# Rescheduling of the output projections, residual adds and stores around the second batch of an LSTM graph kernel

A Trainium2 kernel in raw Bass, reviewed for correctness before it was run.

## The reference

~~~python
import numpy as np
import jax
import jax.numpy as jnp
def _softmax(x, axis=-1):
    return jax.nn.softmax(x, axis=axis)
def _gelu(x):
    return jax.nn.gelu(x, approximate=True)
def _silu(x):
    return jax.nn.silu(x)
def _sigmoid(x):
    return jax.nn.sigmoid(x)
def _layernorm(x, axis=-1, eps=1e-05):
    m = jnp.mean(x, axis=axis, keepdims=True)
    v = jnp.var(x, axis=axis, keepdims=True)
    return (x - m) / jnp.sqrt(v + eps)
def _scatter_add(tgt, idx, src, axis=0):
    return tgt.at[idx].add(src)
def _segment_sum(src, seg, n):
    return jax.ops.segment_sum(src, seg, n)
kernel_name = 'mk_gnn_preln_d1_gnn_r8_b2b481'
def setup_inputs(seed: int=0):
    np.random.seed(seed)
    _w = jnp.asarray
    def _rec_inputs():
        import jax
        import jax.numpy as jnp
        _gk = jax.random.key(seed)
        x = -0.000202 + 1 * jax.random.normal(jax.random.fold_in(_gk, 1), (6250, 128), jnp.float32)
        src = jax.random.randint(jax.random.fold_in(_gk, 2), (200000,), 0, 6250, jnp.int32)
        dst = jnp.minimum((6250 * jax.random.uniform(jax.random.fold_in(_gk, 3), (200000,)) ** 2.0).astype(jnp.int32), 49999)
        _o = jnp.argsort(dst, stable=True)
        src = src[_o]
        dst = dst[_o]
        return (x, src, dst)
    x, src, dst = _rec_inputs()
    def _L0_gnn_setup():
        import jax, jax.numpy as jnp
        import numpy as np
        N = 6250
        DEG = 16
        DIM = 128
        H = 128
        def _lstm_last(seq, w_ih, w_hh, b):
            n = seq.shape[0]
            h_dim = w_hh.shape[1]
            h0 = jnp.zeros((n, h_dim), seq.dtype)
            def step(carry, x_t):
                h, c = carry
                gates = x_t @ w_ih.T + h @ w_hh.T + b
                i, f, g, o = jnp.split(gates, 4, axis=-1)
                c = jax.nn.sigmoid(f) * c + jax.nn.sigmoid(i) * jnp.tanh(g)
                h = jax.nn.sigmoid(o) * jnp.tanh(c)
                return ((h, c), None)
            (h, _), _ = jax.lax.scan(step, (h0, h0), jnp.swapaxes(seq, 0, 1))
            return h
        key = jax.random.key(seed)
        ks = jax.random.split(key, 8)
        x = jax.random.normal(ks[0], (N, DIM), dtype=jnp.float32)
        row = jnp.repeat(jnp.arange(N), DEG)
        col = jax.random.randint(ks[1], (N * DEG,), 0, N)
        edge_index = jnp.stack([row, col]).astype(jnp.int32)
        s = 1.0 / np.sqrt(H)
        w_ih = jax.random.uniform(ks[2], (4 * H, DIM), jnp.float32, -s, s)
        w_hh = jax.random.uniform(ks[3], (4 * H, H), jnp.float32, -s, s)
        b_ih = jax.random.uniform(ks[4], (4 * H,), jnp.float32, -s, s)
        b_hh = jax.random.uniform(ks[5], (4 * H,), jnp.float32, -s, s)
        w_lin = jax.random.uniform(ks[6], (H, H), jnp.float32, -s, s)
        b_lin = jax.random.uniform(ks[7], (H,), jnp.float32, -s, s)
        return {'x': x, 'edge_index': edge_index, 'w_ih': w_ih, 'w_hh': w_hh, 'b_ih': b_ih, 'b_hh': b_hh, 'w_lin': w_lin, 'b_lin': b_lin}
    _L0_gnn_all = _L0_gnn_setup()
    _L0_gnn_in = {k: v for k, v in _L0_gnn_all.items() if k in ('w_ih', 'w_hh', 'b_ih', 'b_hh', 'w_lin', 'b_lin')}
    del _L0_gnn_all
    return {'x': x, 'src': src, 'dst': dst, 'L0_gnn_w_ih': _L0_gnn_in['w_ih'], 'L0_gnn_w_hh': _L0_gnn_in['w_hh'], 'L0_gnn_b_ih': _L0_gnn_in['b_ih'], 'L0_gnn_b_hh': _L0_gnn_in['b_hh'], 'L0_gnn_w_lin': _L0_gnn_in['w_lin'], 'L0_gnn_b_lin': _L0_gnn_in['b_lin']}
def reference(x, src, dst, L0_gnn_w_ih, L0_gnn_w_hh, L0_gnn_b_ih, L0_gnn_b_hh, L0_gnn_w_lin, L0_gnn_b_lin):
    import jax
    import jax.numpy as jnp
    def _L0_gnn_ref(x, edge_index, w_ih, w_hh, b_ih, b_hh, w_lin, b_lin):
        import jax, jax.numpy as jnp
        import numpy as np
        N = 6250
        DEG = 16
        DIM = 128
        H = 128
        def _lstm_last(seq, w_ih, w_hh, b):
            n = seq.shape[0]
            h_dim = w_hh.shape[1]
            h0 = jnp.zeros((n, h_dim), seq.dtype)
            def step(carry, x_t):
                h, c = carry
                gates = x_t @ w_ih.T + h @ w_hh.T + b
                i, f, g, o = jnp.split(gates, 4, axis=-1)
                c = jax.nn.sigmoid(f) * c + jax.nn.sigmoid(i) * jnp.tanh(g)
                h = jax.nn.sigmoid(o) * jnp.tanh(c)
                return ((h, c), None)
            (h, _), _ = jax.lax.scan(step, (h0, h0), jnp.swapaxes(seq, 0, 1))
            return h
        n, d = x.shape
        deg = edge_index.shape[1] // n
        col = edge_index[1]
        seq = x[col].reshape(n, deg, d)
        h_last = _lstm_last(seq, w_ih, w_hh, b_ih + b_hh)
        return h_last @ w_lin.T + b_lin
    edge_index = jnp.stack([src, dst])
    h = jnp.maximum(_layernorm(x, axis=-1), 0.0)
    x = x + _L0_gnn_ref(h, edge_index, L0_gnn_w_ih, L0_gnn_w_hh, L0_gnn_b_ih, L0_gnn_b_hh, L0_gnn_w_lin, L0_gnn_b_lin)
    return x
_drawn_inputs = setup_inputs
def setup_inputs(seed=0):
    import zlib
    import numpy as np
    out = dict(_drawn_inputs(seed))
    spreads = {}
    factors = {'L0_gnn_b_ih': 3.97, 'L0_gnn_b_hh': 4.097}
    for name, (base, spread) in spreads.items():
        noise = np.random.default_rng([zlib.crc32(name.encode()), seed]).standard_normal(out[name].shape)
        drawn = base * np.exp(spread * noise) if base else spread * noise
        out[name] = jnp.asarray(drawn.astype(out[name].dtype))
    for name, factor in factors.items():
        out[name] = (out[name] * factor).astype(out[name].dtype)
    return out
~~~

## The kernel before

This version passed the check below.

~~~python
from contextlib import ExitStack
import concourse.bass as bass
from concourse import mybir
F32 = mybir.dt.float32
F32R = mybir.dt.float32r
I32 = mybir.dt.int32
U32 = mybir.dt.uint32
ALU = mybir.AluOpType
ACT = mybir.ActivationFunctionType
P = 128
EPS = 1e-5
FORGET, INPUT, OUTPUT, CAND = range(4)
class Batch:
    def __init__(self, groups, tail_group, n_steps, before):
        self.groups, self.tail_group, self.before = groups, tail_group, before
        self.width = len(groups)
        self.groups_before = sum(b.width for b in before)
        self.full_width = sum(g != tail_group for g in groups)
        self.body = 2 * self.width
        self.passes = n_steps // 2
        past = [(b.width, b.full_width) for b in before]
        self.unit0 = n_steps * sum(w for w, _ in past)
        self.full0 = n_steps * sum(f for _, f in past)
        self.recurrent0 = (n_steps - 1) * sum(w for w, _ in past)
        self.split0 = (n_steps - 1) * sum(f for _, f in past)
    def group(self, k):
        return self.groups[k % self.width]
    def is_tail(self, k):
        return self.group(k) == self.tail_group
    def first_step(self, i, k):
        return isinstance(i, int) and i == 0 and k < self.width
    def last_step(self, i, k):
        return isinstance(i, int) and i == self.passes - 1 and k >= self.width
    def _full(self, k):
        return self.full_width * (k // self.width) + sum(g != self.tail_group for g in self.groups[:k % self.width])
    def units(self, i, k):
        return self.unit0 + self.body * i + k
    def fulls(self, i, k):
        return self.full0 + 2 * self.full_width * i + self._full(k)
    def recurrents(self, i, k):
        return self.recurrent0 + self.body * i + k - self.width
    def splits(self, i, k):
        return self.split0 + 2 * self.full_width * i + self._full(k)
def lstm_gnn(nc, x, steps, w_ih_t, w_hh_t, b_ih, b_hh, w_lin_t, b_lin, out):
    n_nodes, dim = x.shape
    n_steps, _, n_tiles = steps.shape
    hid = w_hh_t.shape[0]
    gates = 4 * hid
    assert dim == P and hid == P and n_tiles == -(-n_nodes // P)
    full_tiles = n_nodes // P
    tail = n_nodes - full_tiles * P
    assert tail > 0 and full_tiles % 4 == 0 and n_steps % 2 == 0 and n_steps >= 6
    TPG = 4
    W = TPG * P
    BIG = full_tiles // TPG
    GROUPS = BIG + 1
    SLOTS = 6
    half = BIG // 2
    first_half = Batch(list(range(half)), BIG, n_steps, [])
    mid = half + half // 2
    second_half = Batch([*range(half, mid), BIG, *range(mid, BIG)], BIG, n_steps, [first_half])
    batches = [first_half, second_half]
    for b in batches:
        assert 2 * b.full_width % SLOTS == 0 and b.full0 % SLOTS == 0 and b.unit0 % 2 == 0
        assert not b.is_tail(0) and not b.is_tail(b.body - 1)
    FIRST = half * TPG
    assert half == SLOTS and mid < BIG and BIG == 2 * half
    n_units = n_steps * GROUPS
    table = nc.dram_tensor("gate_table", (n_nodes, gates), F32, kind="Internal").ap()
    with ExitStack() as ctx:
        def sb(name, shape, dt=F32):
            return ctx.enter_context(nc.sbuf_tensor(name, shape, dt))
        def sem(name):
            return ctx.enter_context(nc.semaphore(name))
        x_sb = sb("x_sb", [P, n_tiles, dim])
        ident = sb("ident", [P, P])
        w_ih_sb = sb("w_ih_sb", [P, gates])
        w_hh_sb = sb("w_hh_sb", [P, gates])
        w_hh_hi = sb("w_hh_hi", [P, gates], F32R)
        w_hh_lo = sb("w_hh_lo", [P, gates], F32R)
        w_lin_sb = sb("w_lin_sb", [P, dim])
        bias2 = sb("bias2", [2, gates])
        ones2 = sb("ones2", [2, P])
        b_lin_row = sb("b_lin_row", [1, dim])
        bias_all = sb("bias_all", [P, gates])
        b_lin_all = sb("b_lin_all", [P, dim])
        bias_cols = sb("bias_cols", [P, 4])
        stats = sb("stats", [P, n_tiles + FIRST, 6])
        moments = sb("moments", [P, n_tiles + FIRST, 2])
        var_eps, root, inv_root, newton, scale, shift = (
            sb(name, [P, n_tiles + FIRST]) for name in ("var_eps", "root", "inv_root", "newton", "scale", "shift"))
        normed = sb("normed", [P, 2, dim])
        feat = sb("feat", [P, 2, P])
        step_idx = sb("step_idx", [P, 2, n_tiles], I32)
        rows = sb("rows", [P, SLOTS, TPG, gates])
        table_rows = rows[:, 0, :, :]
        tail_rows = sb("tail_rows", [P, 2, gates])
        cell = sb("cell", [P, GROUPS + 2, W])
        first_x = cell[:, half:BIG, :].rearrange("p g (j d) -> p (g j) d", d=dim)
        h_hi = sb("h_hi", [P, BIG, W], F32R)
        h_lo = sb("h_lo", [P, BIG, W], F32R)
        sig = sb("sig", [P, 2, 3, W])
        prod = sb("prod", [P, 2, 2, W])
        first_feat = prod[:, :, 0, :]
        tanh_c = sb("tanh_c", [P, 2, W])
        h_full = sb("h_full", [P, 2, W])
        h_tail = sb("h_tail", [P, tail])
        ps = ctx.enter_context(nc.psum_tensor("ps", [P, 8, 512], F32))
        x_loaded = [sem(f"x_loaded{k}") for k in range(5)]
        weights_loaded = sem("weights_loaded")
        biases_loaded = sem("biases_loaded")
        idx_loaded = [sem(f"idx_loaded{s}") for s in range(2)]
        ones_set = sem("ones_set")
        ident_set = sem("ident_set")
        bias_summed = sem("bias_summed")
        bias_copied = sem("bias_copied")
        stats_done = sem("stats_done")
        moments_done = sem("moments_done")
        root_step = sem("root_step")
        sqrt_done = sem("sqrt_done")
        scales_ready = sem("scales_ready")
        w_split = sem("w_split")
        tile_normed = sem("tile_normed")
        tile_transposed = sem("tile_transposed")
        feat_ready = sem("feat_ready")
        table_summed = sem("table_summed")
        table_row_ready = sem("table_row_ready")
        table_stored = [sem(f"table_stored{k}") for k in range(4)]
        residual_ready = sem("residual_ready")
        first_landed = [sem(f"first_landed{k}") for k in range(2)]
        first_normed = sem("first_normed")
        first_transposed = sem("first_transposed")
        first_feat_ready = sem("first_feat_ready")
        rows_landed = [sem(f"rows_landed{k}") for k in range(SLOTS)]
        tail_landed = [sem(f"tail_landed{s}") for s in range(2)]
        rows_used = sem("rows_used")
        tail_used = sem("tail_used")
        gathers_cleared = sem("gathers_cleared")
        cand_summed = sem("cand_summed")
        gates_summed = sem("gates_summed")
        cand_active = sem("cand_active")
        gates_active = sem("gates_active")
        products_done = sem("products_done")
        cell_ready = sem("cell_ready")
        tanh_c_ready = sem("tanh_c_ready")
        h_computed = sem("h_computed")
        h_hi_ready = sem("h_hi_ready")
        h_lo_ready = sem("h_lo_ready")
        projected = sem("projected")
        out_ready = sem("out_ready")
        out_stored = sem("out_stored")
        def width(g):
            return W if g < BIG else tail
        def wait_from_one(eng, s, value):
            if not isinstance(value, int) or value > 0:
                eng.wait_ge(s, value)
        def passes(eng, body):
            for b in batches:
                body(b, 0)
                with eng.Fori(1, b.passes - 1) as i:
                    body(b, i)
                body(b, b.passes - 1)
        def next_unit(b, i, k):
            if k + 1 < b.body:
                return b, i, k + 1
            if not (isinstance(i, int) and i == b.passes - 1):
                return b, i + 1, 0
            return (batches[1], 0, 0) if b is batches[0] else None
        def split_before(b, i, k):
            if k == 0:
                return None if isinstance(i, int) and i == 0 else (b, i - 1, b.body - 1)
            return None if b.is_tail(k - 1) or b.last_step(i, k - 1) else (b, i, k - 1)
        CHUNKS = 4
        CHUNK = full_tiles // CHUNKS
        ROOT_OPS = 6
        assert CHUNK == 12 and CHUNK % 4 == 0
        block = ctx.enter_context(nc.Block())
        @block.sync
        def _(sp):
            xv = x[0:full_tiles * P, :].rearrange("(n p) d -> p n d", p=P)
            for c in range(CHUNKS):
                t0 = c * CHUNK
                sp.dma_start(x_sb[:, t0:t0 + CHUNK, :], xv[:, t0:t0 + CHUNK, :]).then_inc(x_loaded[c], 16)
                if c == 0:
                    sp.dma_start(step_idx[:, 0, :], steps[0:1, :, :].rearrange("a p n -> p (a n)")
                                 ).then_inc(idx_loaded[0], 16)
                    sp.dma_start(x_sb[0:tail, full_tiles, :], x[full_tiles * P:n_nodes, :]
                                 ).then_inc(x_loaded[CHUNKS], 16)
            def store_tile(t, k, n):
                sp.wait_ge(table_row_ready, t + 1)
                sp.dma_start(table[bass.ds(t * P, n), :], table_rows[0:n, k, :]).then_inc(table_stored[k], 16)
            with sp.Fori(0, full_tiles // 4) as c:
                for k in range(4):
                    store_tile(4 * c + k, k, P)
            store_tile(full_tiles, 0, tail)
            def load_steps(b, i):
                for s in range(2):
                    if isinstance(i, int) and i == 0 and s == 0 and not b.before:
                        continue
                    wait_from_one(sp, rows_used, b.fulls(i, b.width * s) - b.full_width)
                    if b.tail_group in b.groups:
                        wait_from_one(sp, tail_used, 2 * i + s - 1)
                    t = 2 * i + s
                    sp.dma_start(step_idx[:, s, :], steps[bass.ds(t, 1), :, :].rearrange("a p n -> p (a n)")
                                 ).then_inc(idx_loaded[s], 16)
            def store_results(b):
                for k, g in enumerate(b.groups):
                    sp.wait_ge(out_ready, b.groups_before + k + 1)
                    n0, t0 = g * W, g * TPG
                    if g < BIG:
                        sp.dma_start(out[n0:n0 + W, :].rearrange("(n p) d -> p n d", p=P), x_sb[:, t0:t0 + TPG, :]
                                     ).then_inc(out_stored, 16)
                    else:
                        sp.dma_start(out[n0:n_nodes, :], x_sb[0:tail, full_tiles, :]).then_inc(out_stored, 16)
            def loads_and_stores(b, i):
                load_steps(b, i)
                if b.before and isinstance(i, int) and i == b.passes - 1:
                    store_results(first_half)
            passes(sp, loads_and_stores)
            store_results(second_half)
            sp.wait_ge(out_stored, 16 * GROUPS)
        @block.gpsimd
        def _(pool):
            pool.memset(ident[:, :], 0.0).then_inc(ident_set, 1)
            pool.wait_ge(ident_set, 1)
            pool.affine_select(out=ident[:, :], in_=ident[:, :], compare_op=ALU.not_equal, fill=1.0,
                               base=0, pattern=[[-1, P]], channel_multiplier=1).then_inc(ident_set, 1)
            pool.wait_ge(idx_loaded[0], 16)
            pool.sem_inc(gathers_cleared, 1)
            for f in range(FIRST):
                pool.indirect_dma_start(
                    first_x[:, f, :], None, x,
                    bass.IndirectOffsetOnAxis(ap=step_idx[:, 0, f:f + 1].bitcast(U32), axis=0),
                ).then_inc(first_landed[f // CHUNK], 16)
            for f in range(FIRST):
                if f % CHUNK == 0:
                    pool.wait_ge(scales_ready, CHUNKS + f // CHUNK + 1)
                col = n_tiles + f
                nc.gpsimd.tensor_scalar(first_x[:, f, :], first_x[:, f, :], scale[:, col:col + 1],
                                        shift[:, col:col + 1], ALU.mult, ALU.add).then_inc(first_normed, 1)
            for k in range(4):
                pool.wait_ge(table_stored[k], 16 * len(range(k, n_tiles, 4)))
            def gather(b, i):
                for k in range(b.body):
                    g, s = b.group(k), k // b.width
                    if not b.before and b.first_step(i, k):
                        continue
                    if k % b.width == 0:
                        pool.wait_ge(idx_loaded[s], 16 * (b.passes * len(b.before) + i + 1))
                        pool.sem_inc(gathers_cleared, 1)
                    if b.is_tail(k):
                        wait_from_one(pool, tail_used, 2 * i + s - 1)
                        pool.sem_inc(gathers_cleared, 1)
                        pool.indirect_dma_start(
                            tail_rows[0:tail, s, :], None, table,
                            bass.IndirectOffsetOnAxis(
                                ap=step_idx[0:tail, s, full_tiles:full_tiles + 1].bitcast(U32), axis=0),
                        ).then_inc(tail_landed[s], 16)
                        continue
                    slot = b.fulls(0, k) % SLOTS
                    if b.before or not isinstance(i, int) or i > 0:
                        pool.wait_ge(rows_used, b.fulls(i, k) - SLOTS + 1)
                    pool.sem_inc(gathers_cleared, 1)
                    for j in range(TPG):
                        pool.indirect_dma_start(
                            rows[:, slot, j, :], None, table,
                            bass.IndirectOffsetOnAxis(
                                ap=step_idx[:, s, g * TPG + j:g * TPG + j + 1].bitcast(U32), axis=0),
                        ).then_inc(rows_landed[slot], 16)
            passes(pool, gather)
        @block.tensor
        def _(pe):
            pe.wait_ge(ones_set, 1)
            pe.wait_ge(biases_loaded, 48)
            nc.tensor.matmul(ps[:, 0, :], ones2[:, :], bias2[:, :], start=True, stop=True)
            nc.tensor.matmul(ps[:, 1, 0:dim], ones2[0:1, :], b_lin_row[:, :], start=True, stop=True)
            for q in range(4):
                last = nc.tensor.matmul(ps[:, 1, dim + q:dim + q + 1], bias2[:, q * hid:(q + 1) * hid],
                                        ones2[:, 0:1], start=False, stop=True, skip_group_check=True)
            last.then_inc(bias_summed, 1)
            def transpose_tile(t, b, n):
                pe.wait_ge(tile_normed, t + 1)
                wait_from_one(pe, feat_ready, t - 1)
                nc.tensor.transpose(ps[:, 2 + b, 0:n], normed[0:n, b, :], ident[0:n, 0:n]
                                    ).then_inc(tile_transposed, 1)
            def table_tile(t, k, n):
                pe.wait_ge(feat_ready, t + 1)
                wait_from_one(pe, table_row_ready, t - 3)
                nc.tensor.matmul(ps[0:n, 4 + k, :], feat[:, k % 2, 0:n], w_ih_sb[:, :], start=True, stop=True
                                 ).then_inc(table_summed, 1)
            def four_tiles(c):
                last = isinstance(c, int) and c == full_tiles // 4 - 1
                for k in range(4):
                    transpose_tile(4 * c + k + 1, (k + 1) % 2, tail if last and k == 3 else P)
                    table_tile(4 * c + k, k, P)
            pe.wait_ge(ident_set, 2)
            pe.wait_ge(weights_loaded, 48)
            transpose_tile(0, 0, P)
            four_tiles(0)
            with pe.Fori(1, full_tiles // 4 - 1) as c:
                four_tiles(c)
            four_tiles(full_tiles // 4 - 1)
            table_tile(full_tiles, 0, tail)
            def transpose_first(k):
                pe.wait_ge(first_normed, TPG * (k + 1))
                if k == 0:
                    pe.wait_ge(bias_copied, 1)
                elif k == 1:
                    pe.wait_ge(table_row_ready, n_tiles)
                else:
                    pe.wait_ge(first_feat_ready, k - 1)
                for j in range(TPG):
                    last = nc.tensor.transpose(ps[:, 4 * (k % 2) + FORGET, j * P:(j + 1) * P],
                                               first_x[:, TPG * k + j, :], ident[:, :])
                last.then_inc(first_transposed, 1)
            def first_products(k):
                base = 4 * (k % 2)
                pe.wait_ge(first_feat_ready, k + 1)
                if k == 0:
                    pe.wait_ge(feat_ready, n_tiles)
                wait_from_one(pe, cand_active, k - 1)
                nc.tensor.matmul(ps[:, base + CAND, :], w_ih_sb[:, CAND * hid:(CAND + 1) * hid],
                                 first_feat[:, k % 2, :], start=True, stop=True).then_inc(cand_summed, 1)
                wait_from_one(pe, gates_active, k - 1)
                for q in (INPUT, OUTPUT):
                    last = nc.tensor.matmul(ps[:, base + q, :], w_ih_sb[:, q * hid:(q + 1) * hid],
                                            first_feat[:, k % 2, :], start=True, stop=True)
                last.then_inc(rows_used, 1)
            def project(b, k, bank):
                g = b.groups[k]
                pe.wait_ge(h_computed, b.units(b.passes - 1, b.width + k) + 1)
                for j in range(TPG if g < BIG else 1):
                    m = P if g < BIG else tail
                    last = nc.tensor.matmul(ps[0:m, bank, j * dim:(j + 1) * dim], cell[:, g, j * P:j * P + m],
                                            w_lin_sb[:, :], start=(j == 0), stop=True, skip_group_check=True)
                last.then_inc(projected, 1)
            def gate_sums(b, i):
                for k in range(b.body):
                    if not b.before and b.first_step(i, k):
                        continue
                    g, s = b.group(k), k // b.width
                    is_tail, first_step = b.is_tail(k), b.first_step(i, k)
                    base, n = 4 * (k % 2), width(g)
                    unit = b.units(i, k)
                    wait_from_one(pe, cand_active, unit - 1)
                    slot = b.fulls(0, k) % SLOTS
                    if is_tail:
                        pe.wait_ge(tail_landed[s], 16 * (i + 1))
                        tiles = [(tail_rows[0:tail, s, :], tail)]
                    else:
                        uses = b.full0 // SLOTS + 2 * b.full_width // SLOTS * i + (b.fulls(0, k) - b.full0) // SLOTS
                        pe.wait_ge(rows_landed[slot], 16 * TPG * uses)
                        tiles = [(rows[:, slot, j, :], P) for j in range(TPG)]
                    for q in (CAND, INPUT, OUTPUT, FORGET):
                        if q == INPUT:
                            wait_from_one(pe, gates_active, unit - 1)
                        if q == FORGET and first_step:
                            continue
                        if q == FORGET and b.before and isinstance(i, int) and i == 0 and k < b.width + 2:
                            pe.wait_ge(out_ready, half - (b.width + 1 - k))
                        for j, (src, m) in enumerate(tiles):
                            last = nc.tensor.matmul(ps[:, base + q, j * P:j * P + m], src[:, q * hid:(q + 1) * hid],
                                                    ident[0:m, 0:m], start=(j == 0), stop=first_step,
                                                    is_transpose=True, skip_group_check=True)
                        if first_step and q == CAND:
                            last.then_inc(cand_summed, 1)
                    last.then_inc(tail_used if is_tail else rows_used, 1)
                    if first_step:
                        if 1 <= k <= half:
                            wait_from_one(pe, out_ready, k - 2)
                            project(first_half, k - 1, base + FORGET)
                        continue
                    if is_tail:
                        pe.wait_ge(h_computed, unit - b.width + 1)
                        for q in (CAND, FORGET, INPUT, OUTPUT):
                            last = nc.tensor.matmul(ps[:, base + q, 0:n], w_hh_sb[:, q * hid:(q + 1) * hid],
                                                    h_tail[:, :], start=False, stop=True, skip_group_check=True)
                            if q == CAND:
                                last.then_inc(cand_summed, 1)
                        last.then_inc(gates_summed, 1)
                        continue
                    pe.wait_ge(h_lo_ready, b.splits(i, k) - b.full_width + 1)
                    for q in (CAND, FORGET, INPUT, OUTPUT):
                        acc = ps[:, base + q, 0:n]
                        hi = w_hh_hi[:, q * hid:(q + 1) * hid]
                        lo = w_hh_lo[:, q * hid:(q + 1) * hid]
                        nc.tensor.matmul(acc, hi, h_hi[:, g, 0:n], start=False, stop=False, skip_group_check=True)
                        nc.tensor.matmul(acc, hi, h_lo[:, g, 0:n], start=False, stop=False, skip_group_check=True)
                        last = nc.tensor.matmul(acc, lo, h_hi[:, g, 0:n], start=False, stop=True,
                                                skip_group_check=True)
                        if q == CAND:
                            last.then_inc(cand_summed, 1)
                    last.then_inc(gates_summed, 1)
            transpose_first(0)
            for k in range(half):
                if k + 1 < half:
                    transpose_first(k + 1)
                first_products(k)
            pe.wait_ge(w_split, 2)
            passes(pe, gate_sums)
            for k in range(second_half.width):
                pe.wait_ge(gates_active, n_units - 1 if k < 4 else n_units)
                project(second_half, k, k)
        @block.scalar
        def _(act):
            act.dma_start(w_ih_sb[:, :], w_ih_t).then_inc(weights_loaded, 16)
            act.dma_start(bias2[0:1, :], b_ih.rearrange("(a n) -> a n", a=1)).then_inc(biases_loaded, 16)
            act.dma_start(bias2[1:2, :], b_hh.rearrange("(a n) -> a n", a=1)).then_inc(biases_loaded, 16)
            act.dma_start(b_lin_row[:, :], b_lin.rearrange("(a n) -> a n", a=1)).then_inc(biases_loaded, 16)
            act.dma_start(w_hh_sb[:, :], w_hh_t).then_inc(weights_loaded, 16)
            act.dma_start(w_lin_sb[:, :], w_lin_t).then_inc(weights_loaded, 16)
            def take_roots(chunk, cols):
                act.wait_ge(root_step, ROOT_OPS * chunk + 1)
                nc.scalar.activation(root[:, cols], var_eps[:, cols], ACT.Sqrt).then_inc(sqrt_done, 1)
            def norm_tile(t, b, n, chunk):
                act.wait_ge(scales_ready, chunk + 1)
                wait_from_one(act, tile_transposed, t - 1)
                col = 0 if n == tail else t + 1
                nc.scalar.activation(normed[0:n, b, :], x_sb[0:n, bass.ds(t, 1), :].rearrange("p a d -> p (a d)"),
                                     ACT.Identity, bias=shift[0:n, bass.ds(col, 1)],
                                     scale=scale[0:n, bass.ds(col, 1)]).then_inc(tile_normed, 1)
            def relu_tile(t, b, n):
                act.wait_ge(tile_transposed, t + 1)
                nc.scalar.activation(feat[:, b, 0:n], ps[:, 2 + b, 0:n], ACT.Relu).then_inc(feat_ready, 1)
            def feature_chunk(c):
                last = c == CHUNKS - 1
                for k in range(CHUNK):
                    t = CHUNK * c + k
                    relu_tile(t, k % 2, P)
                    if not (last and k == CHUNK - 1):
                        tail_next = last and k == CHUNK - 2
                        norm_tile(t + 2, k % 2, tail if tail_next else P,
                                  0 if tail_next else c + (k + 2) // CHUNK)
                    if c == 0 and k == 1:
                        take_roots(1, slice(CHUNK + 1, 2 * CHUNK + 1))
                    if k == 8:
                        take_roots(c + 2, slice(CHUNK * (c + 2) + 1, CHUNK * (c + 3) + 1))
            take_roots(0, slice(0, CHUNK + 1))
            for k in range(2):
                norm_tile(k, k, P, 0)
            for c in range(CHUNKS):
                feature_chunk(c)
            relu_tile(full_tiles, 0, tail)
            def activate_first(k):
                base = 4 * (k % 2)
                act.wait_ge(cand_summed, k + 1)
                wait_from_one(act, products_done, k - 1)
                nc.scalar.activation(cell[:, GROUPS + k % 2, :], ps[:, base + CAND, :], ACT.Tanh,
                                     bias=bias_cols[:, CAND:CAND + 1]).then_inc(cand_active, 1)
                act.wait_ge(rows_used, k + 1)
                wait_from_one(act, h_computed, k - 1)
                for q in (INPUT, OUTPUT):
                    last = nc.scalar.activation(sig[:, k % 2, q, :], ps[:, base + q, :], ACT.Sigmoid,
                                                bias=bias_cols[:, q:q + 1])
                last.then_inc(gates_active, 1)
            def activate_gates(b, i, k):
                if not b.before and b.first_step(i, k):
                    activate_first(k)
                    return
                buf, n, unit = k % 2, width(b.group(k)), b.units(i, k)
                base = 4 * buf
                act.wait_ge(cand_summed, unit + 1)
                wait_from_one(act, products_done, unit - 1)
                nc.scalar.activation(cell[:, GROUPS + buf, 0:n], ps[:, base + CAND, 0:n], ACT.Tanh
                                     ).then_inc(cand_active, 1)
                if not b.first_step(i, k):
                    act.wait_ge(gates_summed, b.recurrents(i, k) + 1)
                elif b.is_tail(k):
                    act.wait_ge(tail_used, 1)
                else:
                    act.wait_ge(rows_used, b.fulls(i, k) + 1)
                wait_from_one(act, h_computed, unit - 1)
                q0 = INPUT if b.first_step(i, k) else FORGET
                nc.scalar.activation(sig[:, buf, q0:CAND, 0:n], ps[:, base + q0:base + CAND, 0:n], ACT.Sigmoid
                                     ).then_inc(gates_active, 1)
            def tanh_cell(b, i, k):
                g, n = b.group(k), width(b.group(k))
                if b.first_step(i, k):
                    act.wait_ge(products_done, b.units(i, k) + 1)
                else:
                    act.wait_ge(cell_ready, b.recurrents(i, k) + 1)
                nc.scalar.activation(tanh_c[:, k % 2, 0:n], cell[:, g, 0:n], ACT.Tanh).then_inc(tanh_c_ready, 1)
            def round_h(b, i, k):
                act.wait_ge(h_computed, b.units(i, k) + 1)
                nc.scalar.activation(h_hi[:, b.group(k), :], h_full[:, b.fulls(0, k) % 2, :], ACT.Copy
                                     ).then_inc(h_hi_ready, 1)
            def activations(b, i):
                if isinstance(i, int) and i == 0 and not b.before:
                    activate_gates(b, 0, 0)
                for k in range(b.body):
                    if following := next_unit(b, i, k):
                        activate_gates(*following)
                    tanh_cell(b, i, k)
                    if split := split_before(b, i, k):
                        round_h(*split)
            passes(act, activations)
        @block.vector
        def _(dve):
            nc.vector.memset(ones2[:, :], 1.0).then_inc(ones_set, 1)
            nc.vector.memset(moments[:, :, :], 1.0).then_inc(moments_done, 1)
            dve.wait_ge(moments_done, 1)
            def row_stats(t, col, n):
                nc.vector.bn_stats(stats[0:n, bass.ds(col, 1), :].rearrange("p a s -> p (a s)"),
                                   x_sb[0:n, bass.ds(t, 1), :].rearrange("p a d -> p (a d)")
                                   ).then_inc(stats_done, 1)
            def row_moments(col, n, taken):
                dve.wait_ge(stats_done, taken)
                nc.vector.bn_aggr(moments[0:n, bass.ds(col, 1), :].rearrange("p a s -> p (a s)"),
                                  stats[0:n, bass.ds(col, 1), :].rearrange("p a s -> p (a s)")
                                  ).then_inc(moments_done, 1)
            def root_op(op, chunk, cols, taken):
                if op == 0:
                    dve.wait_ge(moments_done, taken)
                else:
                    dve.wait_ge(root_step, ROOT_OPS * chunk + op)
                if op == 0:
                    nc.vector.tensor_scalar(var_eps[:, cols], moments[:, cols, 1], EPS, None, ALU.add
                                            ).then_inc(root_step, 1)
                elif op == 1:
                    dve.wait_ge(sqrt_done, chunk + 1)
                    nc.vector.reciprocal(inv_root[:, cols], root[:, cols]).then_inc(root_step, 1)
                elif op == 2:
                    nc.vector.tensor_tensor(newton[:, cols], inv_root[:, cols], inv_root[:, cols], ALU.mult
                                            ).then_inc(root_step, 1)
                elif op == 3:
                    nc.vector.tensor_tensor(root[:, cols], newton[:, cols], var_eps[:, cols], ALU.mult
                                            ).then_inc(root_step, 1)
                elif op == 4:
                    nc.vector.tensor_scalar(newton[:, cols], root[:, cols], -0.5, 1.5, ALU.mult, ALU.add
                                            ).then_inc(root_step, 1)
                elif op == 5:
                    nc.vector.tensor_tensor(scale[:, cols], inv_root[:, cols], newton[:, cols], ALU.mult
                                            ).then_inc(root_step, 1)
                else:
                    nc.vector.scalar_tensor_tensor(out=shift[:, cols], in0=moments[:, cols, 0], scalar=-1.0,
                                                   in1=scale[:, cols], op0=ALU.mult, op1=ALU.mult
                                                   ).then_inc(scales_ready, 1)
            def bias_tile(t, k, n):
                dve.wait_ge(table_summed, t + 1)
                wait_from_one(dve, table_stored[k], 4 * (t - k))
                nc.vector.tensor_tensor(table_rows[0:n, k, :], ps[0:n, 4 + k, :], bias_all[0:n, :], ALU.add
                                        ).then_inc(table_row_ready, 1)
            dve.wait_ge(x_loaded[0], 16)
            for t in range(CHUNK):
                row_stats(t, t + 1, P)
            dve.wait_ge(x_loaded[CHUNKS], 16)
            row_stats(full_tiles, 0, tail)
            for col in range(1, CHUNK + 1):
                row_moments(col, P, col)
            row_moments(0, tail, CHUNK + 1)
            for op in range(ROOT_OPS + 1):
                root_op(op, 0, slice(0, CHUNK + 1), CHUNK + 2)
            dve.wait_ge(x_loaded[1], 16)
            for t in range(CHUNK, 2 * CHUNK):
                row_stats(t, t + 1, P)
            for col in range(CHUNK + 1, 2 * CHUNK + 1):
                row_moments(col, P, col + 1)
            for op in range(ROOT_OPS + 1):
                root_op(op, 1, slice(CHUNK + 1, 2 * CHUNK + 1), 2 * CHUNK + 2)
            dve.wait_ge(bias_summed, 1)
            nc.vector.tensor_copy(bias_all[:, :], ps[:, 0, :])
            nc.vector.tensor_copy(bias_cols[:, :], ps[:, 1, dim:dim + 4])
            nc.vector.tensor_copy(b_lin_all[:, :], ps[:, 1, 0:dim]).then_inc(bias_copied, 1)
            dve.wait_ge(bias_copied, 1)
            for c in range(2, CHUNKS):
                dve.wait_ge(x_loaded[c], 16)
            for c in range(CHUNKS - 2):
                cols = slice(CHUNK * (c + 2) + 1, CHUNK * (c + 3) + 1)
                for k in range(CHUNK):
                    pair = [CHUNK * (c + 2) + 2 * k + e for e in range(2)] if k < CHUNK // 2 else []
                    for t in pair:
                        row_stats(t, t + 1, P)
                    bias_tile(CHUNK * c + k, k % 4, P)
                    for t in pair:
                        row_moments(t + 1, P, t + 2)
                    for op in {6: (0,), 9: (1, 2), 10: (3, 4), 11: (5, 6)}.get(k, ()):
                        root_op(op, c + 2, cols, CHUNK * (c + 3) + 2)
            def first_stats(f):
                nc.vector.bn_stats(stats[:, bass.ds(n_tiles + f, 1), :].rearrange("p a s -> p (a s)"),
                                   first_x[:, bass.ds(f, 1), :].rearrange("p a d -> p (a d)")
                                   ).then_inc(stats_done, 1)
            for k in range(2):
                dve.wait_ge(first_landed[k], 16 * CHUNK)
            for c in range(CHUNKS - 2, CHUNKS):
                f0 = CHUNK * (c - (CHUNKS - 2))
                for k in range(CHUNK):
                    if k < CHUNK // 2:
                        first_stats(f0 + 2 * k)
                        first_stats(f0 + 2 * k + 1)
                    bias_tile(CHUNK * c + k, k % 4, P)
                    if k < CHUNK // 2:
                        for f in (f0 + 2 * k, f0 + 2 * k + 1):
                            row_moments(n_tiles + f, P, n_tiles + f + 1)
                    for op in {7: (0,), 9: (1, 2), 10: (3, 4), 11: (5, 6)}.get(k, ()):
                        root_op(op, c + 2, slice(n_tiles + f0, n_tiles + f0 + CHUNK), n_tiles + f0 + CHUNK + 1)
            bias_tile(full_tiles, 0, tail)
            dve.wait_ge(weights_loaded, 48)
            nc.vector.tensor_copy(w_hh_hi[:, :], w_hh_sb[:, :]).then_inc(w_split, 1)
            dve.wait_ge(w_split, 1)
            nc.vector.tensor_tensor(w_hh_lo[:, :], w_hh_sb[:, :], w_hh_hi[:, :].bitcast(F32), ALU.subtract
                                    ).then_inc(w_split, 1)
            def add_b_lin(g):
                blin = b_lin_all[:, :].rearrange("p (a d) -> p a d", a=1)
                tiles, m = (slice(g * TPG, g * TPG + TPG), P) if g < BIG else (slice(full_tiles, n_tiles), tail)
                count = tiles.stop - tiles.start
                nc.vector.tensor_tensor(x_sb[0:m, tiles, :], x_sb[0:m, tiles, :],
                                        blin[0:m].to_broadcast([m, count, dim]), ALU.add
                                        ).then_inc(residual_ready, 1)
            def relu_first(k):
                dve.wait_ge(first_transposed, k + 1)
                nc.vector.tensor_scalar(first_feat[:, k % 2, :], ps[:, 4 * (k % 2) + FORGET, :], 0.0, None, ALU.max
                                        ).then_inc(first_feat_ready, 1)
            def products(b, i, k):
                g, buf, n = b.group(k), k % 2, width(b.group(k))
                dve.wait_ge(gates_active, b.units(i, k) + 1)
                if b.first_step(i, k):
                    nc.vector.tensor_tensor(cell[:, g, 0:n], sig[:, buf, INPUT, 0:n], cell[:, GROUPS + buf, 0:n],
                                            ALU.mult).then_inc(products_done, 1)
                else:
                    after_first = isinstance(i, int) and i == 0 and k == b.width
                    wait_from_one(dve, cell_ready, b.recurrents(i, k) - (0 if after_first else 1))
                    pair = cell[:, g:GROUPS + buf + 1:GROUPS + buf - g, 0:n]
                    nc.vector.tensor_tensor(prod[:, buf, :, 0:n], sig[:, buf, FORGET:INPUT + 1, 0:n], pair, ALU.mult
                                            ).then_inc(products_done, 1)
            def new_cell(b, i, k):
                g, buf, n = b.group(k), k % 2, width(b.group(k))
                dve.wait_ge(products_done, b.units(i, k) + 1)
                nc.vector.tensor_tensor(cell[:, g, 0:n], prod[:, buf, 0, 0:n], prod[:, buf, 1, 0:n], ALU.add
                                        ).then_inc(cell_ready, 1)
            def new_h(b, i, k):
                g, buf, n = b.group(k), k % 2, width(b.group(k))
                dve.wait_ge(tanh_c_ready, b.units(i, k) + 1)
                if b.last_step(i, k):
                    dst = cell[:, g, 0:n]
                elif b.is_tail(k):
                    dst = h_tail[:, :]
                else:
                    wait_from_one(dve, h_lo_ready, b.splits(i, k) - 1)
                    dst = h_full[:, b.fulls(0, k) % 2, :]
                nc.vector.tensor_tensor(dst, sig[:, buf, OUTPUT, 0:n], tanh_c[:, buf, 0:n], ALU.mult
                                        ).then_inc(h_computed, 1)
            def low_h(b, i, k):
                g = b.group(k)
                dve.wait_ge(h_hi_ready, b.splits(i, k) + 1)
                nc.vector.tensor_tensor(h_lo[:, g, :], h_full[:, b.fulls(0, k) % 2, :], h_hi[:, g, :].bitcast(F32),
                                        ALU.subtract).then_inc(h_lo_ready, 1)
            def residual(b, k, bank):
                g = b.groups[k]
                tiles, m = (slice(g * TPG, g * TPG + TPG), P) if g < BIG else (slice(full_tiles, n_tiles), tail)
                c = tiles.stop - tiles.start
                if k == 0 and not b.before:
                    dve.wait_ge(residual_ready, GROUPS)
                dve.wait_ge(projected, b.groups_before + k + 1)
                nc.vector.tensor_tensor(x_sb[0:m, tiles, :],
                                        ps[0:m, bank, 0:c * dim].rearrange("p (a d) -> p a d", a=c),
                                        x_sb[0:m, tiles, :], ALU.add).then_inc(out_ready, 1)
            def updates(b, i):
                first_pass = isinstance(i, int) and i == 0 and not b.before
                if first_pass:
                    relu_first(0)
                    relu_first(1)
                    products(b, 0, 0)
                for k in range(b.body):
                    if first_pass and k + 2 < half:
                        relu_first(k + 2)
                    following = next_unit(b, i, k)
                    if following:
                        products(*following)
                    new_h(b, i, k)
                    if following and not following[0].first_step(*following[1:]):
                        new_cell(*following)
                    if split := split_before(b, i, k):
                        low_h(*split)
                    if first_pass:
                        add_b_lin(k)
                    if b.before and isinstance(i, int) and i == 0 and 1 <= k <= half:
                        residual(first_half, k - 1, 4 * (k % 2) + FORGET)
                if first_pass:
                    add_b_lin(BIG)
            passes(dve, updates)
            for k in range(second_half.width):
                residual(second_half, k, k)
_OUT = ((6250, 128), "float32")
def kernel(x, src, dst, L0_gnn_w_ih, L0_gnn_w_hh, L0_gnn_b_ih, L0_gnn_b_hh, L0_gnn_w_lin, L0_gnn_b_lin):
    import numpy as np
    import concourse.bacc as bacc
    from concourse.bass_utils import run_bass_kernel_spmd
    x = np.ascontiguousarray(x)
    n, dim = x.shape
    tiles = -(-n // P)
    dst = np.asarray(dst).reshape(n, -1)
    padded = np.zeros((tiles * P, dst.shape[1]), dst.dtype)
    padded[:n] = dst
    steps = np.ascontiguousarray(padded.reshape(tiles, P, -1).transpose(2, 1, 0))
    def reorder(a):
        i, f, g, o = np.split(np.asarray(a), 4, axis=0)
        return np.concatenate([f, i, o, g], axis=0)
    arrays = {
        "x": x,
        "steps": steps,
        "w_ih_t": np.ascontiguousarray(reorder(L0_gnn_w_ih).T),
        "w_hh_t": np.ascontiguousarray(reorder(L0_gnn_w_hh).T),
        "b_ih": reorder(L0_gnn_b_ih),
        "b_hh": reorder(L0_gnn_b_hh),
        "w_lin_t": np.ascontiguousarray(np.asarray(L0_gnn_w_lin).T),
        "b_lin": np.ascontiguousarray(L0_gnn_b_lin),
    }
    nc = bacc.Bacc("TRN2", target_bir_lowering=False, num_devices=1)
    args = [nc.dram_tensor(k, a.shape, mybir.dt.from_np(a.dtype), kind="ExternalInput").ap()
            for k, a in arrays.items()]
    out = nc.dram_tensor("out", _OUT[0], mybir.dt.from_np(np.dtype(_OUT[1])), kind="ExternalOutput").ap()
    lstm_gnn(nc, *args, out)
    r = run_bass_kernel_spmd(nc, [arrays], core_ids=[0])
    return r.results[0]["out"]
~~~

## The change

The first batch's output projections no longer crowd the opening step of the second batch. Only four of its six groups are projected there, in units 0, 1, 4 and 5, using the forget-gate bank that a first step leaves idle. The other two groups join the second batch's seven in one epilogue that rotates over all eight PSUM banks. Results get one global number, which drives `projected`, `out_ready` and the stores.

~~~diff
--- before.py
+++ after.py
@@ -13,9 +13,8 @@
 class Batch:
     def __init__(self, groups, tail_group, n_steps, before):
         self.groups, self.tail_group, self.before = groups, tail_group, before
         self.width = len(groups)
-        self.groups_before = sum(b.width for b in before)
         self.full_width = sum(g != tail_group for g in groups)
         self.body = 2 * self.width
         self.passes = n_steps // 2
         past = [(b.width, b.full_width) for b in before]
@@ -62,8 +61,12 @@
     batches = [first_half, second_half]
     for b in batches:
         assert 2 * b.full_width % SLOTS == 0 and b.full0 % SLOTS == 0 and b.unit0 % 2 == 0
         assert not b.is_tail(0) and not b.is_tail(b.body - 1)
+    EARLY_UNITS = (0, 1, 4, 5)
+    EARLY = len(EARLY_UNITS)
+    results = [(b, k) for b in batches for k in range(b.width)]
+    assert EARLY <= half and EARLY_UNITS[-1] < second_half.width
     FIRST = half * TPG
     assert half == SLOTS and mid < BIG and BIG == 2 * half
     n_units = n_steps * GROUPS
     table = nc.dram_tensor("gate_table", (n_nodes, gates), F32, kind="Internal").ap()
@@ -202,23 +205,21 @@
                         wait_from_one(sp, tail_used, 2 * i + s - 1)
                     t = 2 * i + s
                     sp.dma_start(step_idx[:, s, :], steps[bass.ds(t, 1), :, :].rearrange("a p n -> p (a n)")
                                  ).then_inc(idx_loaded[s], 16)
-            def store_results(b):
-                for k, g in enumerate(b.groups):
-                    sp.wait_ge(out_ready, b.groups_before + k + 1)
-                    n0, t0 = g * W, g * TPG
-                    if g < BIG:
-                        sp.dma_start(out[n0:n0 + W, :].rearrange("(n p) d -> p n d", p=P), x_sb[:, t0:t0 + TPG, :]
-                                     ).then_inc(out_stored, 16)
-                    else:
-                        sp.dma_start(out[n0:n_nodes, :], x_sb[0:tail, full_tiles, :]).then_inc(out_stored, 16)
-            def loads_and_stores(b, i):
-                load_steps(b, i)
-                if b.before and isinstance(i, int) and i == b.passes - 1:
-                    store_results(first_half)
-            passes(sp, loads_and_stores)
-            store_results(second_half)
+            def store_result(r):
+                b, k = results[r]
+                g = b.groups[k]
+                sp.wait_ge(out_ready, r + 1)
+                n0, t0 = g * W, g * TPG
+                if g < BIG:
+                    sp.dma_start(out[n0:n0 + W, :].rearrange("(n p) d -> p n d", p=P), x_sb[:, t0:t0 + TPG, :]
+                                 ).then_inc(out_stored, 16)
+                else:
+                    sp.dma_start(out[n0:n_nodes, :], x_sb[0:tail, full_tiles, :]).then_inc(out_stored, 16)
+            passes(sp, load_steps)
+            for r in range(GROUPS):
+                store_result(r)
             sp.wait_ge(out_stored, 16 * GROUPS)
         @block.gpsimd
         def _(pool):
             pool.memset(ident[:, :], 0.0).then_inc(ident_set, 1)
@@ -325,9 +326,10 @@
                 for q in (INPUT, OUTPUT):
                     last = nc.tensor.matmul(ps[:, base + q, :], w_ih_sb[:, q * hid:(q + 1) * hid],
                                             first_feat[:, k % 2, :], start=True, stop=True)
                 last.then_inc(rows_used, 1)
-            def project(b, k, bank):
+            def project(r, bank):
+                b, k = results[r]
                 g = b.groups[k]
                 pe.wait_ge(h_computed, b.units(b.passes - 1, b.width + k) + 1)
                 for j in range(TPG if g < BIG else 1):
                     m = P if g < BIG else tail
@@ -356,20 +358,22 @@
                             wait_from_one(pe, gates_active, unit - 1)
                         if q == FORGET and first_step:
                             continue
                         if q == FORGET and b.before and isinstance(i, int) and i == 0 and k < b.width + 2:
-                            pe.wait_ge(out_ready, half - (b.width + 1 - k))
+                            pe.wait_ge(out_ready, 1 + max(r for r, u in enumerate(EARLY_UNITS) if u % 2 == k % 2))
                         for j, (src, m) in enumerate(tiles):
                             last = nc.tensor.matmul(ps[:, base + q, j * P:j * P + m], src[:, q * hid:(q + 1) * hid],
                                                     ident[0:m, 0:m], start=(j == 0), stop=first_step,
                                                     is_transpose=True, skip_group_check=True)
                         if first_step and q == CAND:
                             last.then_inc(cand_summed, 1)
                     last.then_inc(tail_used if is_tail else rows_used, 1)
                     if first_step:
-                        if 1 <= k <= half:
-                            wait_from_one(pe, out_ready, k - 2)
-                            project(first_half, k - 1, base + FORGET)
+                        if k in EARLY_UNITS:
+                            before = [r for r, u in enumerate(EARLY_UNITS) if u < k and u % 2 == k % 2]
+                            if before:
+                                pe.wait_ge(out_ready, before[-1] + 1)
+                            project(EARLY_UNITS.index(k), base + FORGET)
                         continue
                     if is_tail:
                         pe.wait_ge(h_computed, unit - b.width + 1)
                         for q in (CAND, FORGET, INPUT, OUTPUT):
@@ -397,11 +401,14 @@
                     transpose_first(k + 1)
                 first_products(k)
             pe.wait_ge(w_split, 2)
             passes(pe, gate_sums)
-            for k in range(second_half.width):
-                pe.wait_ge(gates_active, n_units - 1 if k < 4 else n_units)
-                project(second_half, k, k)
+            for r in range(EARLY, GROUPS):
+                place = r - EARLY
+                pe.wait_ge(gates_active, n_units - 1 if place < 4 else n_units)
+                if place >= 8:
+                    pe.wait_ge(out_ready, r - 7)
+                project(r, place % 8)
         @block.scalar
         def _(act):
             act.dma_start(w_ih_sb[:, :], w_ih_t).then_inc(weights_loaded, 16)
             act.dma_start(bias2[0:1, :], b_ih.rearrange("(a n) -> a n", a=1)).then_inc(biases_loaded, 16)
@@ -643,15 +650,16 @@
                 g = b.group(k)
                 dve.wait_ge(h_hi_ready, b.splits(i, k) + 1)
                 nc.vector.tensor_tensor(h_lo[:, g, :], h_full[:, b.fulls(0, k) % 2, :], h_hi[:, g, :].bitcast(F32),
                                         ALU.subtract).then_inc(h_lo_ready, 1)
-            def residual(b, k, bank):
+            def residual(r, bank):
+                b, k = results[r]
                 g = b.groups[k]
                 tiles, m = (slice(g * TPG, g * TPG + TPG), P) if g < BIG else (slice(full_tiles, n_tiles), tail)
                 c = tiles.stop - tiles.start
-                if k == 0 and not b.before:
+                if r == 0:
                     dve.wait_ge(residual_ready, GROUPS)
-                dve.wait_ge(projected, b.groups_before + k + 1)
+                dve.wait_ge(projected, r + 1)
                 nc.vector.tensor_tensor(x_sb[0:m, tiles, :],
                                         ps[0:m, bank, 0:c * dim].rearrange("p (a d) -> p a d", a=c),
                                         x_sb[0:m, tiles, :], ALU.add).then_inc(out_ready, 1)
             def updates(b, i):
@@ -672,15 +680,15 @@
                     if split := split_before(b, i, k):
                         low_h(*split)
                     if first_pass:
                         add_b_lin(k)
-                    if b.before and isinstance(i, int) and i == 0 and 1 <= k <= half:
-                        residual(first_half, k - 1, 4 * (k % 2) + FORGET)
+                    if b.before and isinstance(i, int) and i == 0 and k in EARLY_UNITS:
+                        residual(EARLY_UNITS.index(k), 4 * (k % 2) + FORGET)
                 if first_pass:
                     add_b_lin(BIG)
             passes(dve, updates)
-            for k in range(second_half.width):
-                residual(second_half, k, k)
+            for r in range(EARLY, GROUPS):
+                residual(r, (r - EARLY) % 8)
 _OUT = ((6250, 128), "float32")
 def kernel(x, src, dst, L0_gnn_w_ih, L0_gnn_w_hh, L0_gnn_b_ih, L0_gnn_b_hh, L0_gnn_w_lin, L0_gnn_b_lin):
     import numpy as np
     import concourse.bacc as bacc
~~~

## The check

The check is the build for the chip, then a run in the instruction-level simulator with its race detector on. The run must end, and the outputs must be finite and agree with the reference within bounds. The ways it can end:

A. it passes
B. a data race: two accesses to the same memory (SBUF, PSUM or DRAM) that nothing orders, a PSUM bank conflict among them
C. a semaphore race: a wait that different increments can meet, or an increment or clear that is not ordered with a wait and can change what the wait sees
D. deadlock or hang: instructions wait on each other for ever, whether the build finds the cycle, the simulator stops, or the run times out
E. NaN or inf turns up in an output or on the way
F. wrong values: finite, but they differ from the reference by more than the check allows
G. a read of memory that was never written or still holds another tile's data, or an access out of bounds
H. the build refuses the kernel: no space, an operand or instruction that the hardware rules do not allow, or a check of the builder such as low-precision accumulation
I. the chip stops the program with an error

## The review, before the run

The numbers: 6250 nodes give 48 full tiles and a tail of 106 rows. There are 12 big groups, 13 groups in all, and 32 steps. The first batch is groups 0–5, units 0–191. The second batch is groups 6,7,8,12,9,10,11, with the tail at k=3, units 192–415. Results r=0..5 belong to the first batch and r=6..12 to the second.

**Early banks.** Unit 192+k uses bank `base + FORGET`, so k=0 and k=4 use bank 0, and k=1 and k=5 use bank 4.
- At k=0 the INPUT step has already waited for `gates_active` 191. Unit 190, the last whose sigmoid read bank 0, is therefore done. At k=1 the wait is 192, which covers unit 191 on bank 4.
- Units 2 and 3 do not touch banks 0 and 4. PE skips FORGET in a first step, and ScalarE reads from `q0 = INPUT`.
- At k=4 `before` is [0], so PE waits for `out_ready` 1. At k=5 it is [1], so PE waits for 2. Each covers the residual that last read that bank.
- Second-step transposes re-enter FORGET at k=7 (bank 4, readers r=1 and 3) and k=8 (bank 0, readers r=0 and 2). The `max` expression gives waits of 4 and 3, both exact. Later units are guarded by `gates_active`.

**Deadlock.** The k=7 wait needs VectorE to finish iteration k=5. That iteration needs `gates_active` 199 (unit 198), the split of k=4, and `projected` 4. PE issues its share of all of them before unit 199. The waits at k=4 and k=5 need only iterations 0 and 1. Early projections wait for `h_computed` 187 to 190, which belong to the preceding batch.

**Epilogue banks.** This part deserves the least trust, because it newly uses bank 7 and reuses bank 0.
- Places 0–3 wait for `gates_active` 415, so unit 414 has been read out of banks 0–3. Places 4–8 wait for 416, which covers unit 415 on banks 4–7.
- Bank 7 is unit 415's candidate bank. Its tanh precedes the sigmoid that increments `gates_active` on the same in-order engine. The old epilogue already relied on this for bank 3 and unit 414.
- Place 8 (r=12) returns to bank 0 and waits for `out_ready` `r - 7` = 5. That means r=4, the bank's previous occupant, has been read.
- VectorE uses the same `(r - EARLY) % 8`, and each residual waits for `projected` `r + 1`.

**Held data.** Groups 4 and 5 keep their final h in `cell[:, 4]` and `cell[:, 5]` through the whole second batch. That batch writes only cells 6–12 and candidate slots 13 and 14. The strided `pair` slice only reads. `first_x` overlays cells 6–11 and is finished long before. `w_lin_sb` is never rewritten.

**Counts.** `projected` and `out_ready` each have one producing engine, which increments in r order: 4 early plus 9 late is 13. The last projection waits for `h_computed` 192+210+13+1 = 416, the total. `residual_ready` reaches 12+1 = 13 in the first pass, and the r=0 residual waits for 13. `out_stored` gets 13×16, matching its wait.

**Stores.** `store_result` follows the same `results` map and waits for `r + 1`. The `x_sb` regions are disjoint and are not written again after their residual. The stores already came after every `load_steps` and still do, so no ordering that another engine used is removed. Nothing still reads the deleted `groups_before`.

**Shapes and written bits.** Each projection opens its bank with `start=(j == 0)`, and the other columns then overwrite cleared bits, as the Trainium skill's PSUM page describes. The tail (r=9, bank 5) writes 106 partitions by 128 columns, and exactly that area is read. No new operand form appears and the arithmetic is unchanged.

**Python paths.** First-batch first steps leave `gate_sums` through `continue`, so `EARLY_UNITS` acts only in the second batch. With a symbolic `i`, `first_step` is false. The asserts hold: 4 ≤ 6 and 5 < 7.

Chances: A 93%, B 3%, C 1%, D 1%, E 0.3%, F 0.7%, G 0.4%, H 0.5%, I 0.1%.

Forecast: A

## The result

The version passed the check.

## An earlier try

An earlier version of this change deadlocked:

~~~text
DeadlockException: Deadlock detected!
simulate(): machine quiescent with 37 timeline(s) still parked — deadlock:
  core 0 I-168: parked on SemWait { wait: SyncWait { sync_type: semaphore, id: 142, ant_name: Some("rows_used"), wait_mode: sem_ge_reg, wait_value: None, wait_reg: Some("SP_tmp_165") }, receive_overhead_ns: 0 }
  core 0 I-2686: parked on DeviceAcquire { device: Engine { engine: PE, component: WAIT_STAGE }, role: OTHER, parts: DeviceParts { mask: 65535, mode: 0 } }
  core 0 I-2686: parked on SemWait { wait: SyncWait { sync_type: semaphore, id: 156, ant_name: Some("out_ready"), wait_mode: sem_ge_imm, wait_value: Some(4), wait_reg: None }, receive_overhead_ns: 29 }
  core 0 I-2687: parked on DeviceAcquire { device: Engine { engine: PE, component: WAIT_STAGE }, role: OTHER, parts: DeviceParts { mask: 65535, mode: 0 } }
  core 0 I-2688: parked on DeviceAcquire { device: Engine { engine: PE, component: WAIT_STAGE }, role: OTHER, parts: DeviceParts { mask: 65535, mode: 0 } }
  core 0 I-2689: parked on DeviceAcquire { device: Engine { engine: PE, component: WAIT_STAGE }, role: OTHER, parts: DeviceParts { mask: 65535, mode: 0 } }
[cut]
~~~

From that version to this one:

~~~diff
--- before.py
+++ after.py
@@ -681,8 +681,8 @@
                         low_h(*split)
                     if first_pass:
                         add_b_lin(k)
-                    if b.before and isinstance(i, int) and i == 0 and k - 1 in EARLY_UNITS:
-                        residual(EARLY_UNITS.index(k - 1), 4 * ((k - 1) % 2) + FORGET)
+                    if b.before and isinstance(i, int) and i == 0 and k in EARLY_UNITS:
+                        residual(EARLY_UNITS.index(k), 4 * (k % 2) + FORGET)
                 if first_pass:
                     add_b_lin(BIG)
             passes(dve, updates)
~~~

## Why

The riskiest place is the hand-over of the early results between PE and VectorE, and the earlier try decides it. Between that deadlocked version and this one, only the placement of the early residuals changed.

**Order on PE.** In the second batch's first pass, `gate_sums` runs k = 0 to 6 as first steps and projects r = 0, 1, 2, 3 at k = 0, 1, 4, 5. At k=7 (unit 199) it reaches the FORGET wait. The expression `1 + max(r for r, u in enumerate(EARLY_UNITS) if u % 2 == k % 2)` gives 4 there. Unit 199's FORGET transposes, recurrent products, `cand_summed` and `gates_summed` all come after that wait.

**Order on VectorE.** In this pass each trip of `updates` first calls `products(*following)`, then `new_h`, then `new_cell` and `low_h` where they apply, and only then the residual. Trip k=6 therefore begins by waiting for unit 199's `gates_active`.

**The earlier cycle.** That version tested `k - 1 in EARLY_UNITS`, so r=3 was read out at the end of trip k=6. PE at k=7 waited for `out_ready` 4, which comes from that residual. The residual stood behind `products` for unit 199. Those needed ScalarE's gates, which needed PE beyond its wait.

The tool shows PE parked on `out_ready` with `wait_value: Some(4)`. By the code only the k=7 wait on PE has that value: k=4 and k=5 wait for 1 and 2, k=8 for 3, and the epilogue for 5. The parked `rows_used` wait is on an SP register. PE alone increments `rows_used`, so that wait reads as a consequence. The listing is cut, so ScalarE and VectorE are placed by the code alone.

**Why it now runs.** With `k in EARLY_UNITS`, r=3 is read out at the end of trip k=5, which needs gates only up to unit 198. PE issues that unit and projection r=3 before unit 199. The margin is one VectorE trip. The waits at k=4 and k=5 need residuals from trips 0 and 1.

**Early banks.** The residual uses `4 * (k % 2) + FORGET`, and the projection uses `base + FORGET` with `base` equal to `4 * (k % 2)`, at the same k. Bank 4 holds r=1 and then r=3, and bank 0 holds r=0 and then r=2. The waits 4 and 3 at k=7 and k=8 name the last reader of each. With `min` in place of `max`, k=7 would wait for 2 and could overwrite r=3 unread. That is not run.

**Epilogue banks.** Places 0–3 wait for `gates_active` 415, so unit 414 has left banks 0–3. Later places wait for 416, which frees banks 4–7, and bank 7 is newly used here. Place 8 is r=12 on bank 0, and `pe.wait_ge(out_ready, r - 7)` waits for 5, the residual of r=4. Without that line the bank would be rewritten with nothing to order it after VectorE's read (not run).

**Delayed groups.** r=4 and r=5 are projected from `cell[:, 4]` and `cell[:, 5]` after PE's last `gate_sums` of the second batch. That batch writes cells 6–12 and the candidate slots 13 and 14.

**Counts.** Four early and nine late results make 13 for both `projected` and `out_ready`. `results` gives PE, VectorE and the stores the same order.

The evidence does not test each wait by removal. The pass shows that the waits together were enough for this check. It shows neither that each is needed nor that the rescheduling saves time.

## On a chip

No chip run is shown. The PSUM page of the Trainium skill says that two engines in one bank and quadrant at once raise an error and can return wrong data, so on a chip the results rest, among others, on the `gates_active`, `projected` and `out_ready` waits in the code. Whether the new schedule is faster is not shown either.

## The review in hindsight

The forecast was right. The deciding step was the deadlock paragraph: "The k=7 wait needs VectorE to finish iteration k=5. That iteration needs `gates_active` 199 (unit 198)". It placed the residual inside the VectorE trip and checked that the trip asks for nothing from unit 199. The earlier try failed exactly where that statement stops being true, one trip later.

One flaw is the ranking. The review named the epilogue banks as the part that "deserves the least trust". The margin that the earlier try shows to be thin was the early residual against the k=7 wait: moved one trip later, it closes a cycle. The review had the numbers for this but did not say how little slack they left. The order inside `updates`, with `products(*following)` ahead of `residual`, shows it.

The bank and count arithmetic agrees with the code, including the wait of 5 for place 8 and the total of 416 for `h_computed`.

## What to carry to other kernels

When a consumer's work moves to another trip of a software-pipelined loop, write down what that trip waits for before it reaches the moved work. If the trip starts by asking for the next unit, and the producer of that unit waits for the moved work before producing it, the loop deadlocks; here one trip made the difference. When buffers rotate under a new numbering, compute for each reuse which earlier result held the bank, and check that the wait value counts that result's read.
